# A change to a kernel

A Trainium2 kernel in Tile. Each change is traced through the code before it is run; then its result is given, and at the end why.

## The inputs

From the reference program:

~~~python
kernel_name = 'mk_adj_ffn_d1_adj_256_a23c91'
def setup_inputs(seed: int = 0):
    np.random.seed(seed)
    _w = jnp.asarray
    def _rec_inputs():
        import jax
        import jax.numpy as jnp
        _gk = jax.random.key(seed)
        x = -0.000929 + 1 * jax.random.normal(jax.random.fold_in(_gk, 1), (4096, 256), jnp.float32)
        _w = (1.0 + jnp.arange(4096, dtype=jnp.float32)) ** -0.5
        _w = _w / _w.mean()
        _pij = jnp.clip(0.0078125 * _w[:, None] * _w[None, :], 0.0, 1.0)
        _a = jax.random.uniform(jax.random.fold_in(_gk, 2), (4096, 4096)) < _pij
        adj = _a.astype(jnp.int32)
        return x, adj
    x, adj = _rec_inputs()
    def _L0_gnn_setup():
        import jax, jax.numpy as jnp
        import numpy as np
        N, IN_DIM, OUT_DIM, HEADS = (4096, 256, 256, 4)
        HEAD_DIM = OUT_DIM // HEADS
        NEG_INF = -9000000000000000.0
        LN_EPS = 1e-05
        key = jax.random.key(seed)
        ks = jax.random.split(key, 8)
        x = jax.random.normal(ks[0], (N, IN_DIM), dtype=jnp.float32)
        adj = jax.random.randint(ks[1], (N, N), 0, 2, dtype=jnp.int32)
        W = jax.random.normal(ks[2], (HEADS, IN_DIM, HEAD_DIM), dtype=jnp.float32) * (1.0 / np.sqrt(IN_DIM))
        a1 = jax.random.normal(ks[3], (HEADS, HEAD_DIM), dtype=jnp.float32) * (1.0 / np.sqrt(2 * HEAD_DIM))
        a2 = jax.random.normal(ks[4], (HEADS, HEAD_DIM), dtype=jnp.float32) * (1.0 / np.sqrt(2 * HEAD_DIM))
        Wr = jax.random.normal(ks[5], (IN_DIM, OUT_DIM), dtype=jnp.float32) * (1.0 / np.sqrt(IN_DIM))
        br = jax.random.normal(ks[6], (OUT_DIM,), dtype=jnp.float32) * 0.01
        gamma = jnp.ones((OUT_DIM,), dtype=jnp.float32)
        beta = jnp.zeros((OUT_DIM,), dtype=jnp.float32)
        return {'x': x, 'adj': adj, 'W': W, 'a1': a1, 'a2': a2, 'Wr': Wr, 'br': br, 'gamma': gamma, 'beta': beta}
    _L0_gnn_all = _L0_gnn_setup()
    _L0_gnn_in = {k: v for k, v in _L0_gnn_all.items() if k in ('W', 'a1', 'a2', 'Wr', 'br', 'gamma', 'beta', )}
    del _L0_gnn_all
    def _L0_ffn_setup():
        import jax, jax.numpy as jnp
        import numpy as np
        TOP_K = 2
        key = jax.random.key(seed)
        ks = jax.random.split(key, 4)
        B, L, D, H, E = (8, 4096, 256, 1024, 8)
        s = 0.02
        return {'x': jax.random.normal(ks[0], (B, L, D), jnp.float32), 'Wg': jax.random.normal(ks[1], (D, E), jnp.float32) * s, 'bg': jnp.zeros((E,), jnp.float32), 'W1': jax.random.normal(ks[2], (E, D, H), jnp.float32) * s, 'b1': jnp.zeros((E, H), jnp.float32), 'W2': jax.random.normal(ks[3], (E, H, D), jnp.float32) * s, 'b2': jnp.zeros((E, D), jnp.float32)}
    _L0_ffn_all = _L0_ffn_setup()
    _L0_ffn_in = {k: v for k, v in _L0_ffn_all.items() if k in ('Wg', 'bg', 'W1', 'b1', 'W2', 'b2', )}
    del _L0_ffn_all
    return {
        "x": x,
        "adj": adj,
        "L0_gnn_W": _L0_gnn_in["W"],
        "L0_gnn_a1": _L0_gnn_in["a1"],
        "L0_gnn_a2": _L0_gnn_in["a2"],
        "L0_gnn_Wr": _L0_gnn_in["Wr"],
        "L0_gnn_br": _L0_gnn_in["br"],
        "L0_gnn_gamma": _L0_gnn_in["gamma"],
        "L0_gnn_beta": _L0_gnn_in["beta"],
        "L0_ffn_Wg": _L0_ffn_in["Wg"],
        "L0_ffn_bg": _L0_ffn_in["bg"],
        "L0_ffn_W1": _L0_ffn_in["W1"],
        "L0_ffn_b1": _L0_ffn_in["b1"],
        "L0_ffn_W2": _L0_ffn_in["W2"],
        "L0_ffn_b2": _L0_ffn_in["b2"],
    }
~~~

## The kernel

This version passes the check below. Parts that the changes do not touch are left out, as marked.

~~~python
from contextlib import ExitStack
from functools import partial
import concourse.bass as bass
import concourse.tile as tile
from concourse import bass_isa, mybir
from concourse._compat import with_exitstack
from concourse.bass import ts
from concourse.masks import make_identity
F32 = mybir.dt.float32
I32 = mybir.dt.int32
BF16 = mybir.dt.bfloat16
AF = mybir.ActivationFunctionType
OP = mybir.AluOpType
AX = mybir.AxisListType
PSUM = bass.MemoryType.PSUM
P = 128
EPS = 1e-5
SLOPE = 0.2
SPREAD = 40.0
BIG = 1e30
# ... lines 21 to 27 stand in the diff
def over_partitions(vec, n):
    return bass.AP(tensor=vec.tensor, offset=vec.offset, ap=[[0, P], [1, n]])
@with_exitstack
def gat_then_moe(
    ctx: ExitStack,
    tc: tile.TileContext,
    x: bass.AP,
    adjT: bass.AP,
    W: bass.AP,
    a1: bass.AP,
    a2: bass.AP,
    Wr: bass.AP,
    br: bass.AP,
    gamma: bass.AP,
    beta: bass.AP,
    Wg: bass.AP,
    bg: bass.AP,
    W1: bass.AP,
    b1: bass.AP,
    W2: bass.AP,
    b2: bass.AP,
    out: bass.AP,
):
    nc = tc.nc
    N, D = x.shape
    H, _, K = W.shape
    E, _, F = W1.shape
    NT = N // P
    DC = D // P
    FC = F // P
    B = 512
    NB = N // B
    HB = 2
    R = HB * B
# ... lines 62 to 69 stand in the diff
    TB = B // P
    HK = H * K
    Q = 32
    const = ctx.enter_context(tc.tile_pool(name="const", bufs=1))
    small = ctx.enter_context(tc.tile_pool(name="small", bufs=3))
    arow = const.tile([2 * H, 2, K], F32)
    for side, vec in enumerate((a1, a2)):
        nc.gpsimd.dma_start(
            arow[ts(side, H)],
            bass.AP(tensor=vec.tensor, offset=vec.offset, ap=[[K, H], [0, 2], [1, K]]),
        )
    ident = const.tile([P, P], F32)
    make_identity(nc, ident)
    made = nc.cur_bb.bb.instructions[-1]
    lists = nc.dram_tensor("lists", [E * LIST, RW], F32, kind="Internal").ap()
    parts = nc.dram_tensor("parts", [NB, H, B], F32, kind="Internal").ap()
    residual = nc.dram_tensor("residual", [N, D], F32, kind="Internal").ap()
    wg = const.tile([P, DC, Q], F32)
    nc.vector.memset(wg, 0.0)
    bgb = const.tile([P, E], F32)
    def numbers(name, shape, pattern, base=0, step=0):
        t = const.tile(shape, F32, name=name)
        with tc.issue_after(made):
            nc.gpsimd.iota(
                t, pattern=pattern, base=base, channel_multiplier=step,
                allow_small_or_imprecise_dtypes=True,
            )
        return t
    order = numbers("order", [P, E], [[-1, E]], base=E)
    token = numbers("token", [P, NT], [[P, NT]], step=1)
    filled = numbers("filled", [P, E], [[LIST, E]])
    starts = numbers("starts", [P, E], [[LIST, E]])
    ahead = numbers("ahead", [P, P], [[1, P]], step=-1)
    before = const.tile([P, P], BF16)
    all1 = const.tile([P, P], BF16)
# ... lines 105 to 111 stand in the diff
        nc.vector.tensor_scalar(before, ahead, 0.0, None, op0=OP.is_gt)
        nc.vector.tensor_copy(token16, token[:, :2])
    others = const.tile([CH, E], F32)
    strayed = const.tile([P, 1], F32)
    def rows_of(mat, b):
        return mat[ts(b, B), :].rearrange("(t p) d -> p t d", p=P)
    def rstd_of(var, n, part=1.0):
        v = small.tile([P, n], F32, tag="v", name="v")
# ... lines 120 to 129 left out
    def root_steps(var, v, r, n, part=1.0, steps=3, sign=1):
        nc.vector.tensor_scalar(v, var, part, EPS, op0=OP.mult, op1=OP.add)
        yield
        nc.vector.tensor_scalar(
            r.bitcast(I32), v.bitcast(I32), -0.5, 1597463007.0, op0=OP.mult, op1=OP.add
        )
        yield
# ... lines 137 to 148 left out
        for _ in root_steps(var, v, r, n):
# ... lines 150 to 170 left out
    def forward(apart, stack):
        pools = ExitStack()
        moe = pools.enter_context(tc.tile_pool(name="moe", bufs=1))
        fin = pools.enter_context(tc.tile_pool(name="fin", bufs=1))
        ps = pools.enter_context(tc.tile_pool(name="ps", bufs=1, space=PSUM))
# ... lines 176 to 182 left out
            return fin.tile([P, TB, D], F32, tag="first", name=name, bufs=2)
# ... lines 184 to 187 left out
        def bank(shape, name):
            return ps.tile(shape, F32, tag="bank", name=name, bufs=3)
        tiny = fin.tile([P, 1], F32)
        nc.vector.memset(tiny, TINY)
        xr0 = moe.tile([CH, 2, RW], F32)
        xT0 = moe.tile([P, DC, TT], F32)
        w10 = moe.tile([P, DC, F], F32)
        b1r = moe.tile([E * FC, P], F32)
        bT = moe.tile([P, FC, E], F32)
        def turn_biases():
            pb = bank([P, E * FC], "pb")
            order_of(nc.tensor.transpose(pb, b1r, ident[: E * FC, : E * FC]))
            nc.vector.tensor_copy(bT, pb.rearrange("p (e f) -> p f e", e=E))
        plans = [moe]
        def moe_tile(name, shape, dtype=F32):
            return plans[0].tile(shape, dtype, name=name, bufs=1)
        def tables(tag, width):
            return {
                "expert": moe_tile(f"expert{tag}", [P, width]),
                "mark": moe_tile(f"mark{tag}", [P, width]),
                "own": moe_tile(f"own{tag}", [P, width, E]),
                "place": moe_tile(f"place{tag}", [P, width]),
                "rows": moe_tile(f"rows{tag}", [P, width]),
# ... lines 211 to 217 stand in the diff
            more = moe_tile(f"more{name}", [P, E, KT])
            less = moe_tile(f"less{name}", [P, E])
            nc.vector.tensor_scalar(less, n, least, None, op0=OP.subtract)
            nc.vector.tensor_tensor(
                more, less.unsqueeze(2).to_broadcast([P, E, KT]),
                steps.unsqueeze(1).to_broadcast([P, E, KT]), OP.is_gt,
            )
            tiles = moe_tile(f"tiles{name}", [P, E])
            nc.vector.tensor_reduce(tiles, more, AX.X, OP.add)
            return tiles
        def plan(t, width, n, tiles, used):
            wide = [P, width, E]
            upto, past, own, place = t["upto"], t["past"], t["own"], t["place"]
            nc.vector.tensor_copy(upto, tiles)
            for e in range(1, E):
                nc.vector.tensor_tensor(
                    upto[:, e : e + 1], upto[:, e : e + 1], upto[:, e - 1 : e], OP.add
                )
            nc.vector.tensor_tensor(
                past, upto.unsqueeze(1).to_broadcast(wide),
                num[:, :width].unsqueeze(2).to_broadcast(wide), OP.is_le,
            )
            nc.vector.tensor_reduce(t["expert"], past, AX.X, OP.add)
            nc.vector.tensor_tensor(past, past, tiles.unsqueeze(1).to_broadcast(wide), OP.mult)
            nc.vector.tensor_reduce(place, past, AX.X, OP.add)
            nc.vector.tensor_tensor(place, num[:, :width], place, OP.subtract)
            nc.vector.tensor_scalar(
                t["mark"], t["expert"], -1.0, float(E), op0=OP.mult, op1=OP.add
            )
            nc.vector.tensor_tensor(
                own, t["mark"].unsqueeze(2).to_broadcast(wide),
                order.unsqueeze(1).to_broadcast(wide), OP.is_equal,
            )
            if used is not None:
                nc.vector.tensor_tensor(
                    past, own, used.unsqueeze(1).to_broadcast(wide), OP.mult
                )
                nc.vector.tensor_reduce(t["rows"], past, AX.X, OP.add)
                nc.vector.tensor_tensor(place, place, t["rows"], OP.add)
            nc.vector.tensor_scalar(place, place, float(TT), None, op0=OP.mult)
            nc.vector.tensor_tensor(past, own, n.unsqueeze(1).to_broadcast(wide), OP.mult)
            nc.vector.tensor_reduce(t["rows"], past, AX.X, OP.add)
            nc.vector.tensor_tensor(t["rows"], t["rows"], place, OP.subtract)
            table = t["float"]
            nc.vector.tensor_scalar(table[:, 0], t["expert"], float(E - 1), None, op0=OP.min)
            nc.vector.scalar_tensor_tensor(
                table[:, 1], t["expert"], float(LIST), place, op0=OP.mult, op1=OP.add
            )
            nc.vector.tensor_scalar(
                table[:, 1], table[:, 1], filled[:, E - 1 :], None, op0=OP.min
# ... lines 268 to 274 stand in the diff
            nc.vector.tensor_tensor(took, t["upto"], tiles, OP.subtract)
            nc.vector.tensor_scalar(took, took, -1.0, float(width), op0=OP.mult, op1=OP.add)
            nc.vector.tensor_scalar(took, took, 0.0, None, op0=OP.max)
            nc.vector.tensor_tensor(took, took, tiles, OP.min)
            return took
        def plan_early():
            n = moe_tile("ne", [P, E])
            nc.vector.tensor_tensor(n, filled, starts, OP.subtract)
            tiles = whole("e", n, TT - 0.5)
            plan(early, EARLY, n, tiles, None)
            nc.vector.tensor_copy(used, taken(early, EARLY, tiles))
        def plan_mid():
            plans[0] = work
            mid.update(tables("m", MID))
            n = moe_tile("nm", [P, E])
            nc.vector.tensor_tensor(n, filled, starts, OP.subtract)
            left = moe_tile("leftm", [P, E])
            nc.vector.scalar_tensor_tensor(
                left, used, -float(TT), n, op0=OP.mult, op1=OP.add
            )
# ... lines 295 to 335 stand in the diff
                    t["past"], t["own"], others.unsqueeze(1).to_broadcast([CH, width, E]), OP.mult
                )
                nc.vector.tensor_reduce(theirs, t["past"], AX.X, OP.add)
                nc.vector.tensor_scalar(theirs, theirs, inside[:, 0:1], None, op0=OP.subtract)
                new = moe_tile(f"new{name}", [CH, width])
                nc.vector.tensor_scalar(new, t["place"], 0.0, None, op0=OP.is_equal)
                nc.vector.scalar_tensor_tensor(
                    new, t["expert"], float(E), new, op0=OP.is_lt, op1=OP.mult
                )
                nc.vector.tensor_tensor(theirs, theirs, new, OP.mult)
                nc.vector.tensor_tensor(
                    spare[:, :, :2], spare[:, :, :2],
                    theirs.unsqueeze(2).to_broadcast([CH, width, 2]), OP.add,
                )
                t["spare"] = spare
            zeros = moe_tile("zeros", [CH, WT // CH * RW])
            nc.gpsimd.memset(zeros, 0.0)
            ends = moe_tile("ends", [1, E], I32)
            nc.vector.tensor_copy(ends, filled[0:1, :])
            for e in range(E):
                end = nc.values_load(
                    ends[0:1, e : e + 1], engines=[mybir.EngineType.Pool],
                    min_val=e * LIST, max_val=e * LIST + N,
# ... lines 359 to 371 left out
        def queue(ins):
            if last[0] is not None:
                tc.add_manual_dep(
# ... lines 375 to 378 left out
                    reason="the order of the tiles in TensorE",
# ... lines 380 to 382 left out
        def order_of(ins):
            if ordered[0] or strict[0]:
                queue(ins)
            return ins.ins
        why = "the table holds nothing else"
        def entry(t, row, i, top):
            return nc.values_load(
                t["int"][0:1, row, i : i + 1], engines=[mybir.EngineType.SP],
# ... lines 391 to 407 stand in the diff
                    begun.append(nc.sync.dma_start(
                        xb[ts(a, Q), c], rows[:, here : here + Q].rearrange("(k p) d -> p k d", p=Q)
                    ))
            for ins in begun:
                for i in listed:
                    after(ins.ins, i, "rows of the tile")
        def load_first(t, i, w1):
            e = entry(t, 0, i, E - 1)
            nc.sync.dma_start(w1, W1[bass.ds(e, 1)].rearrange("o (c p) f -> p (o c) f", p=P))
        def turn_rows_of(xr, xT):
            for c in range(DC):
                pt = bank([P, TT], "pt")
                for k in range(TT // CH):
                    order_of(nc.tensor.transpose(pt[:, ts(k, CH)], xr[:, k, ts(c, P)], ident))
                if c % 2 == 0 or strict[0] or (ordered[0] and given_out):
                    nc.scalar.copy(xT[:, c, :], pt)
                else:
                    nc.vector.tensor_copy(xT[:, c, :], pt)
        given_out = []
        with ExitStack() as layer:
            gat = layer.enter_context(tc.tile_pool(name="gat", bufs=1))
# ... lines 429 to 514 left out
            acc = [
                [
                    ps.tile([P, B], F32, tag=f"acc{half}{i}", name=f"acc{half}{i}")
# ... lines 518 to 521 left out
            den = ps.tile([P, B], F32, tag="den")
# ... lines 523 to 563 left out
            def keep_turned(b, pt):
                if b in turned:
                    xT = turned[b]
                else:
                    xT = (first_large if b < 2 else large)("xT")
                    xT = xT.rearrange("p t d -> p (t d)").rearrange("p (c i) -> p c i", c=DC)
# ... lines 570 to 608 left out
            def factors(b, two, sc):
                here = slice(b * TB + two.start, b * TB + two.stop)
# ... lines 611 to 622 left out
                marks["top"] = nc.vector.tensor_scalar(
                    part.rearrange("p h t -> p t h"), sc[:, :, H:], 0.0, None, op0=OP.max
                ).ins
                nc.scalar.activation(part, part, AF.Exp, scale=SLOPE - 1.0)
                return part
            def sums_of_centred(blocks):
                po = bank([1, D], "po")
                parts = [(xb, r, t) for xb, r in blocks for t in range(TB)]
# ... lines 631 to 656 left out
            def room_turned(b):
                xT = first_large("xT").rearrange("p t d -> p (t d)")
                turned[b] = xT.rearrange("p (c i) -> p c i", c=DC)
            def first_phase(weigh, norms):
                nc.scalar.activation(warm, tiny, AF.Exp)
                first = rows_loaded(0)
# ... lines 663 to 816 left out
            def project_steps(b, apart):
                xT = turned[b]
                sc = small.tile([P, TB, 2 * H], F32, tag="sc", name="sc")
                rb = residuals("rb")
                here = slice(b * TB, (b + 1) * TB)
                cols, rows = sc[:, :, :H], sc[:, :, H:]
                if not apart:
                    nc.vector.memset(unit[:, here, :, 1], 1.0)
                for t0 in range(0, TB, 2):
# ... lines 826 to 833 left out
                    for t in pair:
                        ph = phs[t - t0]
# ... lines 836 to 851 left out
                turn = part.rearrange("p h t -> p t h")
                if apart:
                    marks["top"] = nc.vector.tensor_scalar(turn, rows, 0.0, None, op0=OP.max).ins
# ... lines 855 to 907 left out
            def rows_of_head(w, j, half, h):
                for g in range(K // Q):
                    here = h % 2 * K + g * Q
# ... lines 911 to 915 left out
            def weights_of_head(w, j, half, h):
                here = PLACE[h] * Q
# ... lines 918 to 921 left out
            def attend(w, j, halves, sums_first=None):
# ... lines 923 to 935 left out
                parts = (first_heads, other_heads)
# ... lines 937 to 945 left out
            def route_rows(b, xe):
                n = xe.shape[1]
                turned_rows = []
                for g in range(0, n, TB):
                    xT = large("xT").rearrange("p t d -> p (t d)")
# ... lines 951 to 960 left out
                for xT in turned_rows:
# ... lines 962 to 968 left out
                    lTs.append(small.tile([P, P], F32, tag="lT", name="lT", bufs=2))
# ... lines 970 to 978 left out
                full = [P, n, E]
# ... lines 980 to 994 left out
                    f = small.tile([P, n], F32, tag="first", name="first")
# ... lines 996 to 1016 left out
                on = small.tile([P, n + 1, E], BF16, tag="on", name="on", bufs=2)
# ... lines 1018 to 1041 left out
                at = small.tile([P, 2, n], I32, tag="at", name="at")
                nc.vector.tensor_copy(at, pos)
                if b == 0:
# ... lines 1045 to 1056 left out
                    po = bank([CH, E], "po")
# ... lines 1058 to 1072 left out
                    least = bank([CH, E], "least")
# ... lines 1074 to 1212 left out
            def last_block(b, u, z, given, xe):
# ... lines 1214 to 1231 left out
                ins = nc.vector.tensor_tensor(y, y, rb, OP.add).ins
# ... lines 1233 to 1241 left out
                r, _ = root_of(mv[:, :, 1], TB)
# ... lines 1243 to 1249 left out
                r, _ = root_of(mv[:, :, 1], TB)
# ... lines 1251 to 1277 left out
            if not apart:
                with tc.tile_pool(name="gen", bufs=2) as work:
                    home[0] = work
                    full = [P, H, B]
# ... lines 1282 to 1290 left out
                    for b in range(NB):
                        mine = range(b * B, (b + 1) * B)
                        rows, top = er0[:, 0], er0[:, 1]
# ... lines 1294 to 1344 left out
            else:
                with tc.tile_pool(name="sep", bufs=2) as work:
# ... lines 1347 to 1372 left out
                    def prepare_at(s):
                        for b in range(2, NB):
                            first = TB * b
# ... lines 1376 to 1388 left out
                    for a in range(NR):
# ... lines 1390 to 1409 left out
                                later = ers[(a + 1) % 2]
                                load_rows(later, (a + 1) * HB, HB, nc.scalar)
                        if a == 0:
                            mean_of_h()
                        er = later
                        if a + 1 < NR:
                            pending = finish_blocks(a)
# ... lines 1417 to 1436 stand in the diff
            nc.sync.dma_start(b2b, b2[bass.ds(e, 1)].to_broadcast([CH, D]))
            if t is early and i == 0:
                w1 = w10
            else:
                w1 = work.tile([P, DC, F], F32, tag="w1", name="w1")
                load_first(t, i, w1)
# ... lines 1443 to 1448 stand in the diff
        def prepare(job):
            t, i, known, nch = job["t"], job["i"], job["known"], job["nch"]
            spread = [P, FC, E]
            bo = work.tile(spread, F32, tag="bo", name="bo")
            nc.vector.tensor_tensor(
                bo, bTk, t["own"][:, i, :].unsqueeze(1).to_broadcast(spread), OP.mult
            )
            bias = work.tile([P, FC], F32, tag="bias", name="bias", bufs=3)
            nc.vector.tensor_reduce(bias, bo, AX.X, OP.add)
            if job["last"]:
                ids = kept.tile([CH, nch], I32, name="ids_last")
            else:
                ids = work.tile([CH, nch], I32, tag="ids", name="ids", bufs=BOTH + LAG)
            if t is early or t is mid:
                nc.vector.tensor_copy(ids, known[:, :, ID - D])
# ... lines 1464 to 1470 stand in the diff
            mark = t["mark"][:CH, i : i + 1]
            one = work.tile([CH, nch], F32, tag="one", name="one")
            nc.vector.scalar_tensor_tensor(
                one, known[:, :, FIRST - D], mark, known[:, :, W_1 - D], op0=OP.is_equal, op1=OP.mult
            )
            share = work.tile([CH, nch], F32, tag="share", name="share", bufs=BOTH + LAG)
            nc.vector.scalar_tensor_tensor(
                share, known[:, :, FIRST - D], mark, known[:, :, W_2 - D], op0=OP.not_equal, op1=OP.mult
            )
# ... lines 1480 to 1486 stand in the diff
            else:
# ... lines 1488 to 1494 stand in the diff
                nc.vector.transpose(
                    xT.rearrange("p c i -> p (c i)"), xr.rearrange("p c k q -> p (c k q)")
                )
# ... lines 1498 to 1508 stand in the diff
                        ph, job["w1"][:, c, ts(f, P)], xT[:, c, :],
                        start=(c == 0), stop=(c == DC - 1),
                    ))
                job["gelu"] = nc.scalar.activation(
                    hT[:, f, :], ph, AF.Gelu, bias=job["bias"][:, f : f + 1]
                ).ins
            return hT
        rounds, optional = [0], [False]
        held_back, last_sums = [], []
        def down(job, hT):
# ... lines 1519 to 1556 stand in the diff
        xe = rows_listed()
        b0 = (NR - 1) * HB
        begun = []
        def between(n):
            if n == 0:
                begun.append(turn_sums(ud))
            for half in range(HB):
                if n == 2 * half:
                    begun.append(last_block(
                        b0 + half, u[:, half], begun[0][:, :, :, half], given[half],
                        xe[:, ts(half, TB)],
                    ))
                if n >= 2 * half and ordered[0]:
                    if next(begun[1 + half], "end") == "end" and half == HB - 1:
# ... lines 1571 to 1585 stand in the diff
            if i in (1, 2):
                given.append(loads_of(b0 + i - 1, (residuals, large)[i - 1]))
        job = jobs[0]
        xT = turn(job)
        for i in range(len(todo)):
# ... lines 1591 to 1598 stand in the diff
                xT = turn(nxt)
            giving = down(job, hT)
            next(giving)
            if nxt:
                next(giving, None)
            between(2 * i + 1)
            job = nxt
        def held(k, top):
            return nc.values_load(
                count[0:1, k : k + 1], min_val=0, max_val=top,
                skip_runtime_bounds_check_because="no lists make more tiles",
            )
        next(giving, None)
        ffn.close()
        pools.close()
        def further():
            nonlocal work, ps
            optional[0] = True
            with (
# ... lines 1618 to 1640 stand in the diff
            for o in last_sums:
                nc.gpsimd.memset(o, 0.0)
    given = [add().ins for add in held_back]
    tc.declare_no_dep(given[1], given[0].name, reason="other rows, or nothing added")
_INS = [
    "x", "adj", "L0_gnn_W", "L0_gnn_a1", "L0_gnn_a2", "L0_gnn_Wr", "L0_gnn_br",
    "L0_gnn_gamma", "L0_gnn_beta", "L0_ffn_Wg", "L0_ffn_bg", "L0_ffn_W1", "L0_ffn_b1",
    "L0_ffn_W2", "L0_ffn_b2",
]
def kernel(**inputs):
# ... lines 1651 to 1655 left out
    for name in _INS:
# ... lines 1657 to 1659 left out
        args.append(
            nc.dram_tensor(f"in_{name}", a.shape, mybir.dt.from_np(a.dtype), kind="ExternalInput").ap()
        )
    args.append(nc.dram_tensor("out_0", inputs["x"].shape, F32, kind="ExternalOutput").ap())
# ... lines 1664 to 1667 left out
~~~

## The check

Each version is built for the chip and then run in the instruction-level simulator with its race detector on. The run must end, and the outputs must be finite and agree with the reference within bounds. A version can fail by a data race, a semaphore race, a deadlock, NaN or inf, wrong values, a read of memory that it has not written, or a refusal by the build. The simulator fills memory that was never written with NaN and refuses most reads of bytes that still belong to an earlier tile. Tile gives a tile its slot at its first write; tiles of one tag take their slots in the order in which the code first writes them, while other ready work may be reordered; a deadlock over slots is found when the kernel is built.

## Change 1, to the kernel above

~~~diff
--- before.py
+++ after.py
@@ -21,7 +21,8 @@
 TINY = 1e-27
 CH = P
 TT = 2 * CH
-WT = 3 * CH
+WT = 4 * CH
+FINAL = (16, 15, 15, 15, 13, 13, 12, 9)
 LIST = 36 * CH
 PLACE = (2, 3, 0, 1)
 ORDER = (1, 0, 2, 3)
@@ -62,8 +63,9 @@
     NR = N // R
     EARLY, BOTH = (-(-(2 * (N - k * R) - E * (TT - 1)) // TT) for k in (2, 1))
     MID = BOTH - EARLY
-    LATE = (2 * N + E * (TT - 1)) // TT - BOTH
-    SURE, SURE_WIDE = 14, 2
+    LATE = 2 * N // TT - BOTH
+    SURE = 2
+    ROOM = 10
     KT = -(-N // TT)
     LAG = 6
     W_1, W_2, ID, FIRST, RW = D, D + 1, D + 2, D + 3, D + 4
@@ -105,7 +107,7 @@
     nc.vector.memset(all1, 1.0)
     steps = numbers("steps", [P, KT], [[TT, KT]])
     num = numbers("num", [P, LATE], [[1, LATE]])
-    inside = numbers("inside", [CH, 3], [[CH, 3]], step=1)
+    inside = numbers("inside", [CH, 4], [[CH, 4]], step=1)
     across = numbers("across", [P, CH], [[1, CH]])
     token16 = const.tile([P, 2], BF16)
     def made_of_numbers():
@@ -211,7 +213,6 @@
                 "float": moe_tile(f"float{tag}", [P, 2, width]),
                 "int": moe_tile(f"int{tag}", [P, 2, width], I32),
                 "past": moe_tile(f"past{tag}", [P, width, E]),
-                "parts": 3 if tag == "w" else 2,
                 "upto": moe_tile(f"upto{tag}", [P, E]),
             }
         def whole(name, n, least):
@@ -268,7 +269,7 @@
             )
             nc.vector.tensor_copy(t["int"], table)
             return t
-        early, mid, rest, broad = tables("e", EARLY), {}, {}, {}
+        early, mid, rest, final, over = tables("e", EARLY), {}, {}, {}, {}
         used = moe_tile("used", [P, E])
         def taken(t, width, tiles):
             took = moe_tile(f"took{width}", [P, E])
@@ -295,41 +296,95 @@
             tiles = whole("m", left, TT - 0.5)
             plan(mid, MID, n, tiles, used)
             nc.vector.tensor_tensor(used, used, taken(mid, MID, tiles), OP.add)
+        def plan_final(n):
+            t = final
+            wide = [P, E, E]
+            t.update({
+                name: moe_tile(name + "f", shape) for name, shape in (
+                    ("own", wide), ("past", wide), ("expert", [P, E]), ("mark", [P, E]),
+                    ("place", [P, E]), ("rows", [P, E]), ("float", [P, 2, E]),
+                )
+            })
+            t["int"] = moe_tile("intf", [P, 2, E], I32)
+            own, past = t["own"], t["past"]
+            size, key = moe_tile("size", [P, E]), moe_tile("key", [P, E])
+            nc.vector.scalar_tensor_tensor(
+                size, used, -float(TT), n, op0=OP.mult, op1=OP.add
+            )
+            nc.vector.scalar_tensor_tensor(
+                key, size, float(E), order, op0=OP.mult, op1=OP.add
+            )
+            nc.vector.tensor_tensor(
+                past, key.unsqueeze(1).to_broadcast(wide),
+                key.unsqueeze(2).to_broadcast(wide), OP.is_gt,
+            )
+            nc.vector.tensor_reduce(key, past, AX.X, OP.add)
+            nc.vector.tensor_tensor(
+                own, key.unsqueeze(1).to_broadcast(wide),
+                num[:, :E].unsqueeze(2).to_broadcast(wide), OP.is_equal,
+            )
+            for what, into in (order, "mark"), (used, "place"), (size, "rows"):
+                nc.vector.tensor_tensor(past, own, what.unsqueeze(1).to_broadcast(wide), OP.mult)
+                nc.vector.tensor_reduce(t[into], past, AX.X, OP.add)
+            table = t["float"]
+            nc.vector.tensor_scalar(
+                t["expert"], t["mark"], -1.0, float(E), op0=OP.mult, op1=OP.add
+            )
+            nc.vector.tensor_scalar(t["place"], t["place"], float(TT), None, op0=OP.mult)
+            nc.vector.tensor_copy(table[:, 0], t["expert"])
+            nc.vector.scalar_tensor_tensor(
+                table[:, 1], t["expert"], float(LIST), t["place"], op0=OP.mult, op1=OP.add
+            )
+            nc.vector.tensor_copy(t["int"], table)
+        def plan_over():
+            t = over
+            t.update({name: final[name] for name in ("own", "mark")})
+            rows, table = moe_tile("rowso", [P, E]), moe_tile("floato", [P, 2, E])
+            spare = moe_tile("spareo", [CH, E, 2])
+            t.update(rows=rows, int=moe_tile("into", [P, 2, E], I32), spare=spare)
+            nc.vector.tensor_copy(spare, inside[:, 0:1].unsqueeze(2).to_broadcast(spare.shape))
+            nc.vector.tensor_copy(table, final["float"])
+            for i in range(E):
+                nc.vector.tensor_scalar(
+                    table[:, 1, i : i + 1], table[:, 1, i : i + 1], float(FINAL[i] * Q), None,
+                    op0=OP.add,
+                )
+                nc.vector.tensor_scalar(
+                    rows[:, i : i + 1], final["rows"][:, i : i + 1], -float(FINAL[i] * Q), None,
+                    op0=OP.add,
+                )
+            nc.vector.tensor_copy(t["int"], table)
         def plan_rest():
             plans[0] = kept
             rest.update(tables("r", LATE))
-            broad.update(tables("w", E))
             n = moe_tile("nr", [P, E])
             nc.vector.tensor_tensor(n, filled, starts, OP.subtract)
             left = moe_tile("left", [P, E])
             nc.vector.scalar_tensor_tensor(
                 left, used, -float(TT), n, op0=OP.mult, op1=OP.add
             )
-            tiles = whole("r", left, 0.0)
-            full = whole("h", left, float(CH))
-            odd = moe_tile("odd", [P, E])
-            nc.vector.tensor_tensor(odd, tiles, full, OP.subtract)
-            nc.vector.tensor_scalar(full, tiles, 2.0, None, op0=OP.is_ge)
-            nc.vector.tensor_tensor(odd, odd, full, OP.mult)
-            nc.vector.scalar_tensor_tensor(tiles, odd, -2.0, tiles, op0=OP.mult, op1=OP.add)
+            tiles = whole("r", left, TT - 0.5)
+            nc.vector.tensor_scalar(tiles, tiles, -1.0, 0.0, op0=OP.add, op1=OP.max)
             plan(rest, LATE, n, tiles, used)
             nc.vector.tensor_tensor(used, used, tiles, OP.add)
-            plan(broad, E, n, odd, used)
-            counts = moe_tile("counts", [P, 4])
+            plan_final(n)
+            counts = moe_tile("counts", [P, E + 3])
+            above = counts[:, 3:]
+            for i in range(E):
+                nc.vector.tensor_scalar(
+                    above[:, i : i + 1], final["rows"][:, i : i + 1], FINAL[i] * Q + 0.5, None,
+                    op0=OP.is_gt,
+                )
             nc.vector.tensor_copy(counts[:, 0:1], rest["upto"][:, E - 1 :])
-            nc.vector.tensor_copy(counts[:, 1:2], broad["upto"][:, E - 1 :])
-            more = moe_tile("more", [P, 3])
+            nc.vector.tensor_copy(counts[:, 2:3], strayed)
+            more = moe_tile("more", [P, 2])
             nc.vector.tensor_scalar(more[:, 0:1], counts[:, 0:1], SURE + 0.5, None, op0=OP.is_gt)
-            nc.vector.tensor_scalar(
-                more[:, 1:2], counts[:, 1:2], SURE_WIDE + 0.5, None, op0=OP.is_gt
-            )
-            nc.vector.tensor_copy(more[:, 2:3], strayed)
-            nc.vector.tensor_reduce(counts[:, 2:3], more, AX.X, OP.max)
-            nc.vector.tensor_copy(counts[:, 3:4], strayed)
+            nc.vector.tensor_reduce(more[:, 1:2], counts[:, 2:], AX.X, OP.max)
+            nc.vector.tensor_reduce(counts[:, 1:2], more, AX.X, OP.max)
             nc.vector.tensor_copy(count, counts)
-            for t, name in (rest, "r"), (broad, "w"):
+            for t, name, chunks in (rest, "r", 2), (final, "f", 4):
                 width = t["own"].shape[1]
-                spare = moe_tile(f"spare{name}", [CH, width, t["parts"]])
+                spare = moe_tile(f"spare{name}", [CH, width, chunks])
                 nc.vector.tensor_copy(spare, inside[:, 0:1].unsqueeze(2).to_broadcast(spare.shape))
                 theirs = moe_tile(f"theirs{name}", [CH, width])
                 nc.vector.tensor_tensor(
@@ -391,17 +446,22 @@
                 min_val=0, max_val=top, skip_runtime_bounds_check_because=why,
             )
         def load_rows_of(t, i, xr):
-            rows = t["parts"] * CH
+            rows = TT
             first = entry(t, 1, i, E * LIST - WT)
             ins = nc.sync.dma_start(
                 xr, lists[bass.ds(first, rows), :].rearrange("(c p) d -> p c d", p=CH)
             ).ins
             for i in listed:
                 after(ins, i, "rows of the tile")
+        def rows_of_job(t, i):
+            return FINAL[i] * Q if t is final else TT
         def load_blocks_of(t, i, xb, known):
             first = entry(t, 1, i, E * LIST - WT)
-            rows = lists[bass.ds(first, t["parts"] * CH), :]
-            begun = [nc.sync.dma_start(known, rows[:, D:].rearrange("(c p) d -> p c d", p=CH))]
+            n = known.shape[1] * CH
+            begun = [nc.sync.dma_start(
+                known, lists[bass.ds(first, n), D:].rearrange("(c p) d -> p c d", p=CH)
+            )]
+            rows = lists[bass.ds(first, rows_of_job(t, i)), :]
             for c in range(DC):
                 for a in range(P // Q):
                     here = c * P + a * Q
@@ -1417,20 +1477,29 @@
                             next(pending)
                     strict[0] = False
         kept = stack.enter_context(tc.tile_pool(name="kept", bufs=1, side="right"))
-        count = kept.tile([P, 4], I32, name="count")
+        count = kept.tile([P, E + 3], I32, name="count")
         bTk = kept.tile([P, FC, E], F32, name="bTk")
         nc.vector.tensor_copy(bTk, bT)
         ffn = ExitStack()
         work = ffn.enter_context(tc.tile_pool(name="ffn", bufs=2))
         full_rows = [xr0]
+        joined = {}
+        for quads in (1, 2):
+            to = kept.tile([P, quads * Q], F32, name=f"joined{quads}")
+            nc.vector.tensor_reduce(
+                to.rearrange("p (q m) -> p q m", m=Q),
+                ident.rearrange("p (q b m) -> p q m b", q=quads, m=Q), AX.X, OP.add,
+            )
+            joined[quads] = to
         def fetch(t, i):
-            nch = t["parts"]
+            rows = rows_of_job(t, i)
+            nch = -(-rows // CH)
             if t is early or t is mid:
                 xr = full_rows[i + EARLY * (t is mid)]
                 known = xr[:, :, D:]
             else:
-                xr = work.tile([P, DC, t["parts"] * CH // Q, Q], F32, tag="xr", name="xr")
-                known = work.tile([CH, t["parts"], RW - D], F32, tag="known", name="known")
+                xr = work.tile([P, DC, rows // Q, Q], F32, tag="xr", name="xr")
+                known = work.tile([CH, nch, RW - D], F32, tag="known", name="known")
                 load_blocks_of(t, i, xr, known)
             e = entry(t, 0, i, E - 1)
             b2b = work.tile([CH, D], F32, tag="b2b", name="b2b")
@@ -1443,6 +1512,7 @@
             w2 = work.tile([P, FC, D], F32, tag="w2", name="w2")
             nc.sync.dma_start(w2, W2[bass.ds(e, 1)].rearrange("o (c p) d -> p (o c) d", p=P))
             job = {"t": t, "i": i, "xr": xr, "known": known, "w1": w1, "w2": w2, "nch": nch, "b2b": b2b}
+            job["rows"] = rows
             job["last"] = t is rest and i == SURE - 1
             job["into"] = out[: N - R] if t is early or t is mid else out
             return job
@@ -1464,7 +1534,7 @@
             else:
                 no = work.tile([CH, nch], F32, tag="no", name="no")
                 nc.vector.scalar_tensor_tensor(
-                    no, inside[:, :nch], t["rows"][:CH, i : i + 1], t["spare"][:, i, :],
+                    no, inside[:, :nch], t["rows"][:CH, i : i + 1], t["spare"][:, i, :nch],
                     op0=OP.is_ge, op1=OP.mult,
                 )
                 nc.vector.tensor_tensor(ids, no, known[:, :, ID - D], OP.add)
@@ -1480,7 +1550,7 @@
             nc.vector.tensor_tensor(share, share, one, OP.add)
             job.update(bias=bias, ids=ids, share=share)
         def turn(job):
-            xr, nch = job["xr"], job["nch"]
+            xr = job["xr"]
             if given_out:
                 with tc.issue_after(given_out[-1]):
                     prepare(job)
@@ -1488,7 +1558,7 @@
                 prepare(job)
             if job["t"] is early and job["i"] == 0:
                 return xT0
-            xT = work.tile([P, DC, nch * CH], F32, tag="xT", name="xT")
+            xT = work.tile([P, DC, job["rows"]], F32, tag="xT", name="xT")
             if job["t"] is early or job["t"] is mid:
                 turn_rows_of(xr, xT)
             else:
@@ -1498,11 +1568,11 @@
             return xT
         turns = [0]
         def up(job, xT):
-            nch = job["nch"]
-            hT = work.tile([P, FC, nch * CH], F32, tag="hT", name="hT")
+            rows = job["rows"]
+            hT = work.tile([P, FC, rows], F32, tag="hT", name="hT", bufs=1)
             for f in range(FC):
                 tag = ("acc00", "acc10", "acc01")[turns[0] % 3]
-                ph = ps.tile([P, nch * CH], F32, tag=tag, name="ph")
+                ph = ps.tile([P, rows], F32, tag=tag, name="ph")
                 turns[0] += 1
                 for c in range(DC):
                     order_of(nc.tensor.matmul(
@@ -1519,38 +1589,72 @@
             w2, ids, share, nch, b2b = (job[k] for k in ("w2", "ids", "share", "nch", "b2b"))
             b2s = []
             for k in range(nch):
-                b2s.append(work.tile([CH, D], F32, tag="b2s", name="b2s", bufs=4 if apart else 3))
+                b2s.append(work.tile([CH, D], F32, tag="b2s", name="b2s", bufs=4))
                 with tc.issue_after(job["gelu"]):
                     nc.scalar.activation(b2s[k], b2b, AF.Identity, scale=share[:, k : k + 1])
-            for k in range(nch):
+            def room():
+                rounds[0] += 1
                 if optional[0]:
-                    po = bank([CH, D], "po")
-                else:
-                    po = ps.tile([CH, D], F32, tag=("acc11", "den")[rounds[0] % 2], name="po")
-                rounds[0] += 1
+                    return bank([CH, D], "po")
+                return ps.tile([CH, D], F32, tag=("acc11", "den")[rounds[0] % 2], name="po")
+            def product(k, size):
+                po = room()
                 for f in range(FC):
                     order_of(nc.tensor.matmul(
-                        po, hT[:, f, ts(k, CH)], w2[:, f, :], start=(f == 0), stop=(f == FC - 1)
+                        po[:size], hT[:, f, k * CH : k * CH + size], w2[:, f, :],
+                        start=(f == 0), stop=(f == FC - 1),
                     ))
-                if k + 1 == nch:
-                    yield
+                return po
+            def give(k, size, po):
                 if job["last"]:
                     o = kept.tile([CH, D], F32, name=f"o_last{k}")
                     last_sums.append(o)
                 else:
                     o = work.tile([CH, D], F32, tag="o", name="o", bufs=2 * LAG - 3 if apart else 2)
                 given_out.append(nc.vector.scalar_tensor_tensor(
-                    o, po, share[:, k : k + 1], b2s[k], op0=OP.mult, op1=OP.add
+                    o[:size], po[:size], share[:size, k : k + 1], b2s[k][:size],
+                    op0=OP.mult, op1=OP.add,
                 ).ins)
                 add = partial(
                     nc.gpsimd.indirect_dma_start, job["into"],
-                    bass.IndirectOffsetOnAxis(ap=ids[:, k : k + 1], axis=0), o, None,
+                    bass.IndirectOffsetOnAxis(ap=ids[:size, k : k + 1], axis=0), o[:size], None,
                     compute_op=OP.add,
                 )
                 if job["last"]:
                     held_back.append(add)
                 else:
                     add()
+            full, some = divmod(job["rows"], CH)
+            split = some in (Q, 2 * Q)
+            chunks = [(k, CH) for k in range(full)]
+            if split:
+                quads = some // Q
+                groups = FC // (P // Q // quads)
+                po = room()
+                for n in range(groups):
+                    for g in range(P // Q):
+                        q, b = divmod(g, P // Q // quads)
+                        f = b * groups + n
+                        here = full * CH + q * Q
+                        order_of(nc.tensor.matmul(
+                            po[ts(g, Q)], hT[:, f, here : here + Q], w2[:, f, :],
+                            start=(n == 0), stop=(n == groups - 1),
+                        ))
+                pieces = work.tile([P, D], F32, tag="pieces", name="pieces", bufs=1)
+                nc.vector.tensor_copy(pieces, po)
+            elif some:
+                chunks.insert(0, (full, some))
+            for n, (k, size) in enumerate(chunks):
+                po = product(k, size)
+                if n + 1 == len(chunks):
+                    yield
+                give(k, size, po)
+                if split and n == 0:
+                    po = room()
+                    order_of(nc.tensor.matmul(
+                        po[:some], joined[quads], pieces, start=True, stop=True
+                    ))
+                    give(full, some, po)
         fresh()
         ordered[0] = True
         u, ud = sums_out()
@@ -1571,15 +1675,15 @@
                         ordered[0] = False
                         plan_rest()
         todo = [(early, i) for i in range(EARLY)] + [(mid, i) for i in range(MID)]
-        todo += [(broad, i) for i in range(SURE_WIDE)] + [(rest, i) for i in range(SURE)]
+        todo += [(final, i) for i in range(E)] + [(rest, i) for i in range(SURE)]
         plan_mid()
         jobs = [fetch(*todo[0])]
         given = []
         def load_full(i):
-            xr = work.tile([CH, 2, RW], F32, tag="early", name="early", bufs=BOTH - 2)
+            xr = work.tile([CH, 2, RW], F32, tag="early", name="early", bufs=ROOM)
             load_rows_of(*((early, i) if i < EARLY else (mid, i - EARLY)), xr)
             full_rows.append(xr)
-        for i in range(1, BOTH - 1):
+        for i in range(1, ROOM + 1):
             load_full(i)
             if i in (1, 4):
                 jobs.append(fetch(*todo[len(jobs)]))
@@ -1591,8 +1695,8 @@
             if i + 1 == len(jobs) and i + 1 < len(todo):
                 jobs.append(fetch(*todo[i + 1]))
             nxt = jobs[i + 1] if i + 1 < len(todo) else None
-            if i == 2:
-                load_full(BOTH - 1)
+            if i >= 2 and len(full_rows) < BOTH:
+                load_full(len(full_rows))
             hT = up(job, xT)
             between(2 * i)
             if nxt:
@@ -1618,23 +1722,29 @@
                 tc.tile_pool(name="more", bufs=2) as work,
                 tc.tile_pool(name="moreps", bufs=1, space=PSUM) as ps,
             ):
-                for k, t, least, top in (0, rest, SURE, LATE), (1, broad, SURE_WIDE, E):
-                    tiles = held(k, top)
-                    with ExitStack() as nest:
-                        for i in range(least, top):
-                            nest.enter_context(tc.If(tiles > i))
-                            given_out.clear()
-                            job = fetch(t, i)
-                            for _ in down(job, up(job, turn(job))):
-                                pass
+                def extra(t, i):
+                    given_out.clear()
+                    job = fetch(t, i)
+                    for _ in down(job, up(job, turn(job))):
+                        pass
+                tiles = held(0, LATE)
+                with ExitStack() as nest:
+                    for i in range(SURE, LATE):
+                        nest.enter_context(tc.If(tiles > i))
+                        extra(rest, i)
+                plans[0] = work
+                plan_over()
+                for i in range(E):
+                    with tc.If(held(3 + i, 1) > 0):
+                        extra(over, i)
         return held, further, held_back, last_sums
     held, further, held_back, last_sums = forward(True, ctx)
-    with tc.If(held(2, 1) > 0):
+    with tc.If(held(1, 1) > 0):
         further()
-        with tc.If(held(3, 1) > 0):
+        with tc.If(held(2, 1) > 0):
             with ExitStack() as again:
                 held, further, rest_of_sums, _ = forward(False, again)
-                with tc.If(held(2, 1) > 0):
+                with tc.If(held(1, 1) > 0):
                     further()
                 for add in rest_of_sums:
                     add()
~~~

### Trace

1. The hunks in order.
 - Constants: `WT` goes 384→512. `FINAL` is added. `LATE`, `SURE` and `ROOM` change, and `inside` gets four columns.
 - Planning: `"parts"` and `broad` go. `plan_final` and `plan_over` come. `plan_rest` holds back one full tile per expert, and `counts`/`count` grow to E+3 columns.
 - Loads: `load_blocks_of` takes `rows_of_job` rows. `known` takes whole chunks.
 - `kept` gains `joined1` and `joined2`. `fetch` sizes `xr` and `known` by rows.
 - `prepare` slices spare, `turn` sizes `xT`, and `up` makes `hT` with bufs=1 and `ph` up to one bank.
 - `down` gets `room`, `product`, `give`, a quadrant-split product into `acc11`/`den`, and `pieces`.
 - Tag `early` has 10 slots with later loads. The job list and the optional part change.

2. Constants. N=4096, E=8, TT=256, R=1024. EARLY=ceil(2056/256)=9, BOTH=ceil(4104/256)=17, MID=8, LATE=32-17=15. `num[:, :width]` is read with widths 9, 8, 15 and E=8, so 15 columns suffice. Full tiles never exceed 32 in all, so the rest needs no more than 15.

3. Does every row land in a job? `whole("r", left, TT - 0.5)` counts k with left-255.5 > 256k, which is floor(left/256). After -1 and max 0, `size` is 0..511. `FINAL[0]*Q`=512 holds the largest. For the others the overflow is at most 511-288=223, below the 256 rows of an `over` job. `above` uses FINAL·32+0.5, so exactly full does not trigger. Coverage is complete on either branch.

4. Sorting. `order` is 8-e, from 1 to 8, and key = 8·size+order is distinct for distinct (size, e). `past[i,j]` = key[j] > key[i]; its row sum is a rank 0..7. The reduce writes `key` while reading `past`, so nothing is overwritten early. `own[i,e]` = rank[e]==i; `mark` = 8-e, `expert` = e, and place and rows follow. `used` has been updated by the rest's tiles before `plan_final(n)`.

5. Are all `counts` columns written before the copy? Column 0 comes from upto, 2 from strayed, 3..10 from the loop, then 1 from `more`. `more[:, 1:2]` reduces columns 2..10, all written by then. `held(3 + i, 1)` reaches column 10 of 11. The outer conditions moved to columns 1 and 2, which match.

6. List bounds. LIST=4608, and first ≤ e·4608+4096, so 512 more rows end inside the expert's region. `known` for FINAL=15 reads 4·128=512 rows while `xr` reads 480; both start at or before `filled`. The `zeros` tile now has WT//CH=4 chunks. The DMA that stores it is left out, so its use of WT cannot be checked here. The `over` start is unclamped but used only under its If, where it lies below filled.

7. Duplicate indices within one scatter-add lose an addend, as the Trainium skill states under the DMA rules. Could padding index p equal a real id? Padding adds `spare` to a zero id. At place 0, chunks 0 and 1 take `others`. Chunks 2 and 3 hold list positions of at least 256, and with a list in token order (the routing lines are left out) their ids exceed 127. Places above 0 likewise. `over` starts at least 288 rows in, so p is free there.

8. Shapes for job final 1 (480 rows): xr [128,2,15,32]; the destination [32,15,32] matches `(k p) d -> p k d`. xT [128,2,480] is 960 columns, a multiple of 32. ph [128,480] and [128,512] are at most 2048 bytes, one bank. `inside[:, :4]` and spare [CH,8,4] match; `rest` has nch=2 and spare of 2.

9. Split product, 416 rows: full=3, some=32, quads=1, groups=2. For g=0..3, b=g and f=2g+n, covering 0..7 once. For quads=2: groups=4, q=g//2, b=g%2, f=4b+n, each q covering 0..7; that size is absent from FINAL. Four groups interleave in one bank: does the second `start` clear the first? By the skill's PSUM page the cleared region is bank × written quadrants, and groups in different quadrants are independent. Each `po[ts(g, Q)]` is one quadrant. All use K=128, so they are column tiles, which may share a bank.

10. `joined`: ident viewed as q m b and summed over b gives 1 at p=(q,b,m), column q·32+m. The matmul with `pieces` then adds the partial sums of each output row. `pieces` is written whole from a `po` whose four quadrants are all written. The vector copy has one PSUM input and an SBUF output; legal.

11. PSUM slots. For 416 rows: room A (split), copy; room B (chunk 0), give; room A (joined), give; room B, give; room A, yield, give. Each reuse follows the traced reader of the old tile. The next job's first room is B, whose reader is already traced. One yield per job is kept, including 480 rows, where chunks are (3,96),(0),(1),(2).

12. `hT` bufs=1: `up(nxt)` follows `next(giving)`, and all products, split ones included, come before that yield. No new `hT` tile is first written ahead of an old reader. `b2s` needs 4 at once and has 4; the prior job's last give is traced by `next(giving, None)` before the next `down`.

13. `early` ring: the first loop loads 1..10, then i=2 loads 11 into the slot of 1, up to i=7 loading 16. Tile 1 was turned and its `known` read in iteration 0, tile 2 in iteration 1. `fetch(3)` at i=2 needs index 3; a fetch of 12 at i=11 finds all 17. The SP wait is therefore only for traced work. The load still waits for `listed`.

14. Does `final` exist when fetched? Index 17 is fetched at i=16, the place where `broad` stood at the same BOTH, after the `between` calls. The last job is rest 1, nch=2, giving two held adds, as `given[1], given[0]` needs. If it were a filler tile, both chunks would add zeros to the same rows without order; this depends on data. The count of full tiles usually makes 7-m or more, m being the remainders' sum over 256, so two is probable.

15. Space: `early` falls by 5·2080 bytes and hT by 8 KiB; xr and xT grow by 2 KiB each, pieces by 1 KiB, zeros by 1 KiB. Net shrinkage in ffn; the growth in `kept` is small against it.

16. Optional part: `plans[0] = work` precedes `plan_over`, and `final` lives in `kept`, still open. All its jobs have 256 rows, so no split is met and `bank` serves both chunks.

17. Weighing: no certain fault was found. The riskiest new access is the interleaved accumulation in four quadrants, closed by `start=(n == 0)` with `po[ts(g, Q)]`. Remaining doubts are the data-dependent filler in the unordered last adds and the unseen routing lines. The forecast is a pass.

Verdict before the run: it passes the check (chance of passing: 77 in 100).

### Result

The version passed the check. It also gave the right result on a Trainium2 chip.

## Why change 1 passed

A near version deadlocked:

~~~text
DeadlockException: Deadlock detected!
Tile b2s_25144 (needed by I-25145, InstActivation from kernel.py::1594) is waiting for a slot of tag 'b2s' (without tag= or offset=, a tile's tag is its name) of pool 'ffn' (bufs=3); all of that tag's slots are held by b2s_25138, b2s_25140, b2s_25142.
Tile b2b_25219 (needed by I-25220, InstDMACopy from kernel.py::1506) is waiting for a slot of tag 'b2b' (without tag= or offset=, a tile's tag is its name) of pool 'ffn' (bufs=2); all of that tag's slots are held by b2b_24943, b2b_25081.
Tile po_25174 (needed by I-25175, InstMatmult from kernel.py::1603) is waiting for a slot of tag 'den' of pool 'ps' (bufs=1); all of that tag's slots are held by po_25146.
[cut]
~~~

From that version to this one:

~~~diff
--- before.py
+++ after.py
@@ -1590,5 +1590,5 @@
             b2s = []
             for k in range(nch):
-                b2s.append(work.tile([CH, D], F32, tag="b2s", name="b2s", bufs=4 if apart else 3))
+                b2s.append(work.tile([CH, D], F32, tag="b2s", name="b2s", bufs=4))
                 with tc.issue_after(job["gelu"]):
                     nc.scalar.activation(b2s[k], b2b, AF.Identity, scale=share[:, k : k + 1])
~~~

The easiest place to break was the `b2s` ring in `down`. Its loop `for k in range(nch)` creates and writes all nch tiles before any `give`, and `final` raises nch to 4. For 480 rows, `divmod` gives full=3, some=96. That is not a split, so `chunks.insert(0, (full, some))` puts chunk 3 first, and the first `give` reads `b2s[3]`, the tile written last.

With three slots, tiles 0 to 2 hold the ring. Tile 3 waits for one of their gives. Those gives write later `o` tiles, and tiles of one tag are first written in code order, so they stand behind the give of chunk 3. The message fits: `b2s_25144` waits with 25138, 25140 and 25142 holding the slots. `po_25174` waits for `den`, held by `po_25146`, likely chunk 3's product. `bufs=3` names the `forward(False, again)` build, since the near line is `bufs=4 if apart else 3`.

`bufs=4` gives every chunk its own slot in both builds, so the first give never depends on a later one. The deciding rule is the slot order stated with the check, plus the message. A 512-row job reads `b2s[0]` first and a 416-row job gives chunk 0 before chunk 3, so by the code three slots should serve those (not run).

The trace in hindsight. The forecast was right. Step 12 carries the point in one clause, "`b2s` needs 4 at once and has 4", and step 11 lists the 480-row order (3,96),(0),(1),(2). The two were never joined, so why four slots are needed went unsaid; step 17 named the four-quadrant accumulation as the riskiest place instead.



The pass settles, for the test's inputs, the step 9 doubt about interleaved groups, and the chip's right result supports it. The filler doubt of step 14 is not settled for other inputs. Steps 6 and 7 rested on left-out lines, the store of `zeros` and the routing; step 14's "two is probable" was an estimate.

To carry over. When a change raises the number of tiles that a loop writes before their first reader, and reorders the readers so that the last-written tile is read first, compare the ring's `bufs` with that number in every build of the function, including the `apart` false one.
